# A change to a kernel

A Trainium2 kernel in Tile for eight cores. Each change is traced through the code before it is run; then its result is given, and at the end why.

## The inputs

From the reference program:

~~~python
kernel_name = 'mk_seq_postln_d2_jaxref_r4_6b682e'
~~~

The reference program's inputs, by name, type and shape, before any split over the cores:

~~~text
L0_attn_x: bfloat16 [8, 1024, 256]
L0_attn_qkv_weight: bfloat16 [768, 256]
L0_attn_proj_weight: bfloat16 [256, 256]
L0_attn_proj_bias: bfloat16 [256]
L0_ffn_router_w: bfloat16 [8, 256]
L0_ffn_router_b: bfloat16 [8]
L0_ffn_experts_inter: bfloat16 [7, 256, 1024]
L0_ffn_experts_out: bfloat16 [7, 1024, 256]
L1_attn_W_q: bfloat16 [256, 256]
L1_attn_W_k: bfloat16 [256, 256]
L1_attn_W_v: bfloat16 [256, 256]
L1_attn_b_q: bfloat16 [256]
L1_attn_b_k: bfloat16 [256]
L1_attn_b_v: bfloat16 [256]
L1_ffn_gate: bfloat16 [8, 256]
L1_ffn_corr_bias: bfloat16 [8]
L1_ffn_w1: bfloat16 [8, 128, 128]
L1_ffn_w2: bfloat16 [8, 128, 128]
L1_ffn_fc1_w: bfloat16 [128, 256]
L1_ffn_fc2_w: bfloat16 [256, 128]
L1_ffn_up_w: bfloat16 [1024, 256]
L1_ffn_down_w: bfloat16 [256, 1024]
~~~

## The kernel

This version passes the check below.

~~~python
from contextlib import ExitStack
import numpy as np
import ml_dtypes
import concourse.bass as bass
from concourse import mybir
from concourse.kernels.custom_comms.mesh import tile_mesh_allgather_device, tile_mesh_alltoall_device
from concourse.replica_groups import get_cc_xor_peer_info
GROUPS = [list(range(8))]
F = mybir.ActivationFunctionType
A = mybir.AluOpType
X = mybir.AxisListType.X
F32, BF, F16 = mybir.dt.float32, mybir.dt.bfloat16, mybir.dt.float16
U32 = mybir.dt.uint32
E = mybir.EngineType
CH = ((0, 1), (1, 1), (2, 2), (4, 2), (6, 1), (7, 1))
S = 160
NS = 7 * S
NK = (NS + 127) // 128
CAP = 1024.0
def input_shard_spec():
    return {}
def _consts():
    eye = np.eye(128)
    tri = np.triu(np.ones((128, 128)), 1)
    ones = np.ones((128, 128))
    blk = np.kron(np.eye(16), np.ones((8, 8)))
    blk16 = np.kron(np.eye(16), np.ones((8, 1)))
    iota = np.tile(np.arange(S)[None, :], (128, 1))
    slot = np.full((128, NK), -5.0)
    for k in range(NK):
        for p in range(128):
            s = k * 128 + p
            if s < NS:
                slot[p, k] = s % S
    i8 = np.tile(np.arange(8)[None, :], (128, 1))
    c16 = np.concatenate([eye, tri, ones, iota], 1).astype(np.float16)
    cb = np.concatenate([eye, ones], 1).astype(ml_dtypes.bfloat16)
    c32 = np.concatenate([blk, blk16, slot, i8, np.full((128, 1), 1e-5), np.full((128, 1), 1e-15 / 1024), np.ones((128, 1))], 1).astype(np.float32)
    lt = (np.arange(8)[None, :] < np.arange(8)[:, None]).astype(np.float32)
    return c16, cb, c32, lt
def kernel(tc, ins, outs):
    nc = tc.nc
    c16n, cbn, c32n, ltn = _consts()
    c16d, cbd, c32d, ltd = (nc.inline_tensor(a, name=n) for a, n in ((c16n, "k16"), (cbn, "kbf"), (c32n, "k32"), (ltn, "klt")))
    out = outs[0]
    with (
        tc.sbuf_pool(name="sb", bufs=1) as sb,
        tc.sbuf_pool(name="wk", bufs=2) as wk,
        ExitStack() as late,
        tc.tile_pool(name="dr", bufs=1, space=bass.MemoryType.DRAM) as dr,
        tc.manual_schedule(engines={E.SP}),
        ExitStack() as man,
    ):
        moe, att, psA = ExitStack(), ExitStack(), ExitStack()
        mp = moe.enter_context(tc.sbuf_pool(name="mp", bufs=1))
        x1p = moe.enter_context(tc.sbuf_pool(name="x1p", bufs=1))
        ap = att.enter_context(tc.sbuf_pool(name="ap", bufs=1))
        ps = [psA.enter_context(tc.psum_pool(name="psA", bufs=1))]
        nmm = [8]
        def mm512():
            return ps[0].tile([128, 512], F32, name="mm", bufs=nmm[0])
        def tr16(dt):
            return mm512()[:].bitcast(dt)
        cnt = [0]
        def ev(eng, o, i, func=F.Copy):
            if eng == "a":
                nc.scalar.activation(o, i, func)
            elif func == F.Relu:
                nc.vector.tensor_scalar(o, i, 0.0, None, op0=A.max)
            else:
                nc.vector.tensor_copy(o, i)
        def evac(o, i, func=F.Copy):
            cnt[0] += 1
            ev("a" if cnt[0] % 2 else "v", o, i, func)
        c16 = sb.tile([128, c16n.shape[1]], F16, name="c16")
        cb = sb.tile([128, cbn.shape[1]], BF, name="cb")
        c32 = sb.tile([128, c32n.shape[1]], F32, name="c32")
        lt = sb.tile([128, 8], F32, name="lt")
        eye16, tri16, ones16, iota16 = (c16[:, a:b] for a, b in ((0, 128), (128, 256), (256, 384), (384, 384 + S)))
        eyeb, onesb = cb[:, 0:128], cb[:, 128:256]
        blk, blk16, slotc, i8c = (c32[:, a:b] for a, b in ((0, 128), (128, 144), (144, 144 + NK), (144 + NK, 152 + NK)))
        epsc = c32[:, 152 + NK : 153 + NK]
        epsd = c32[:, 153 + NK : 154 + NK]
        onec = c32[:, 154 + NK : 155 + NK]
        x = ins["L0_attn_x"]
        qkvw = ap.tile([128, 6, 256], BF, name="qkvw")
        qsrc = ins["L0_attn_qkv_weight"].rearrange("(a p) c -> p a c", p=128)
        nc.scalar.dma_start(out=qkvw[:, 2:6], in_=qsrc[:, 2:6])
        nc.sync.dma_start(out=cb[:], in_=cbd[:, :])
        nc.scalar.preload_act_table_set("natural_log_exp_and_others")
        pid = nc.sync.partition_id()
        xb = ap.tile([128, 8, 256], BF, name="xb")
        xsrc = x[bass.ds(pid, 1)].rearrange("o (p t) c -> p (o t) c", t=8)
        for h in range(2):
            nc.sync.dma_start(out=xb[:, 4 * h : 4 * h + 4], in_=xsrc[:, 4 * h : 4 * h + 4])
        xi = sb.tile([128, 8, 256], BF, name="xi")
        xis = x.rearrange("b (j r) c -> j r b c", r=8)[:, bass.ds(pid, 1)].rearrange("j o b c -> j (o b) c")
        nc.scalar.dma_start(out=qkvw[:, 0:2], in_=qsrc[:, 0:2])
        for h in range(2):
            nc.sync.dma_start(out=xi[:, 4 * h : 4 * h + 4], in_=xis[:, 4 * h : 4 * h + 4])
        nc.sync.dma_start(out=c32[:], in_=c32d[:, :])
        nc.sync.dma_start(out=c16[:], in_=c16d[:, :])
        nc.sync.dma_start(out=lt[:], in_=ltd[bass.ds(pid, 1), :].to_broadcast([128, 8]))
        def load(name, shape, src, pool=None):
            t = (pool or sb).tile(shape, BF, name=name)
            nc.sync.dma_start(out=t[:], in_=src[:] if not isinstance(src, bass.AP) else src)
            return t
        projw = load("projw", [128, 2, 256], ins["L0_attn_proj_weight"].rearrange("(a p) c -> p a c", p=128))
        pb = load("pb", [1, 256], ins["L0_attn_proj_bias"].rearrange("(o c) -> o c", o=1))
        rw = load("rw", [8, 256], ins["L0_ffn_router_w"])
        rb = load("rb", [1, 8], ins["L0_ffn_router_b"].rearrange("(o c) -> o c", o=1))
        wi, wo = [], []
        def load_expert(e):
            wi.append(load(f"wi{e}", [128, 2, 1024], ins["L0_ffn_experts_inter"][e].rearrange("(a p) i -> p a i", p=128), mp))
            wo.append(load(f"wo{e}", [128, 8, 256], ins["L0_ffn_experts_out"][e].rearrange("(a p) c -> p a c", p=128), mp))
        load_expert(0)
        def transposes(dst3, blocks, ident, dt, eng=None):
            P = blocks[0].shape[0]
            t = tr16(dt)
            v = t[:, 0 : len(blocks) * P].rearrange("p (n q) -> p n q", q=P)
            for n, b in enumerate(blocks):
                nc.tensor.transpose(v[:, n, :], b, ident)
            (evac if eng is None else (lambda o, i: ev(eng, o, i)))(dst3, v)
        wqkvT = ap.tile([128, 2, 6, 128], BF, name="wqkvT")
        xbT = ap.tile([128, 2, 8, 128], BF, name="xbT")
        xiT = ap.tile([128, 2, 8, 128], BF, name="xiT")
        for c in range(2):
            transposes(wqkvT[:, c, 2:6], [qkvw[:, a, c * 128 : c * 128 + 128] for a in range(2, 6)], eyeb, BF)
        kk = ap.tile([128, 8, 256], BF, name="kk")
        vv = ap.tile([128, 8, 2, 130], BF, name="vv")
        nc.gpsimd.memset(vv[:, :, :, 128:130], 1.0)
        for h in range(2):
            for c in range(2):
                transposes(xbT[:, c, 4 * h : 4 * h + 4], [xb[:, t, c * 128 : c * 128 + 128] for t in range(4 * h, 4 * h + 4)], eyeb, BF)
        vkp = [mm512() for i in range(2)]
        def vk_acc(t):
            for i in range(2):
                nc.tensor.matmul(vkp[i][:, 0:129], lhsT=kk[:, t, i * 128 : i * 128 + 128], rhs=vv[:, t, i, 0:129], start=(t == 0), stop=(t == 7))
        for t in range(8):
            p = mm512()
            for c in range(2):
                nc.tensor.matmul(p[:], lhsT=xbT[:, c, t], rhs=wqkvT[:, c, 2:6].rearrange("p a q -> p (a q)"), start=(c == 0), stop=(c == 1))
            ev("av"[t % 2], kk[:, t], p[:, 0:256], F.Relu)
            ev("av"[t % 2], vv[:, t, :, 0:128], p[:, 256:512].rearrange("p (i q) -> p i q", i=2), F.Relu)
            if t > 1:
                vk_acc(t - 2)
        vk_acc(6)
        vk_acc(7)
        pay = ap.tile([128, 2, 9], F32, name="pay")
        for i in range(2):
            vm = wk.tile([128, 128], F32, name="vm")
            nc.vector.scalar_tensor_tensor(vm[:], vkp[i][:, 0:128], 1.0 / 1024, blk, op0=A.mult, op1=A.mult)
            nc.vector.reduce_sum(pay[:, i, 0:8], vm[:].rearrange("p (h e) -> p e h", e=8), axis=X)
            nc.vector.tensor_scalar(pay[:, i, 8:9], vkp[i][:, 128:129], 1.0 / 1024, None, op0=A.mult)
        vka = ap.tile([128, 16, 9], F32, name="vka")
        tile_mesh_allgather_device(tc, vka[:].rearrange("p (r i) f -> p r (i f)", r=8), pay[:].rearrange("p i f -> p (i f)"), "R p f -> S p R f", replica_groups=GROUPS)
        hold = sb.tile([1, 8], F32, name="hold")
        nc.sync.dma_start(out=hold[:], in_=vka[0:1, 0, 0:8])
        wq = load("wq", [128, 2, 256], ins["L1_attn_W_q"].rearrange("(a p) c -> p a c", p=128))
        wk_ = load("wk_", [128, 2, 256], ins["L1_attn_W_k"].rearrange("(a p) c -> p a c", p=128))
        wv = load("wv", [128, 2, 256], ins["L1_attn_W_v"].rearrange("(a p) c -> p a c", p=128))
        bq = load("bq", [128, 2], ins["L1_attn_b_q"].rearrange("(a p) -> p a", p=128))
        gate = load("gate", [8, 256], ins["L1_ffn_gate"])
        up = load("up", [128, 8, 256], ins["L1_ffn_up_w"].rearrange("(a p) c -> p a c", p=128))
        fc1 = load("fc1", [128, 256], ins["L1_ffn_fc1_w"])
        fc2 = load("fc2", [128, 2, 128], ins["L1_ffn_fc2_w"].rearrange("(a p) l -> p a l", p=128))
        w1 = load("w1", [128, 8, 128], ins["L1_ffn_w1"].rearrange("e i l -> i e l"))
        load_expert(1)
        w2 = load("w2", [128, 8, 128], ins["L1_ffn_w2"].rearrange("e l i -> l e i"))
        down = load("down", [128, 2, 1024], ins["L1_ffn_down_w"].rearrange("(a p) s -> p a s", p=128))
        for e in range(2, 4):
            load_expert(e)
        bv = load("bv", [128, 256], ins["L1_attn_b_v"].rearrange("(o c) -> o c", o=1).to_broadcast([128, 256]))
        cbias = load("cbias", [128, 8], ins["L1_ffn_corr_bias"].rearrange("(o c) -> o c", o=1).to_broadcast([128, 8]))
        for c in range(2):
            transposes(wqkvT[:, c, 0:2], [qkvw[:, a, c * 128 : c * 128 + 128] for a in range(2)], eyeb, BF)
        qT = ap.tile([128, 2, 8, 128], BF, name="qT")
        for h in range(2):
            for c in range(2):
                transposes(xiT[:, c, 4 * h : 4 * h + 4], [xi[:, t, c * 128 : c * 128 + 128] for t in range(4 * h, 4 * h + 4)], eyeb, BF, "a")
        for h in range(2):
            for i in range(2):
                p = mm512()
                for c in range(2):
                    nc.tensor.matmul(p[:], lhsT=wqkvT[:, c, i], rhs=xiT[:, c, 4 * h : 4 * h + 4].rearrange("p a q -> p (a q)"), start=(c == 0), stop=(c == 1))
                ev("a", qT[:, i, 4 * h : 4 * h + 4].rearrange("p a q -> p (a q)"), p[:], F.Relu)
        projT = sb.tile([128, 2, 2, 128], BF, name="projT")
        for c in range(2):
            transposes(projT[:, c], [projw[:, a, c * 128 : c * 128 + 128] for a in range(2)], eyeb, BF, "a")
        rwT = sb.tile([128, 2, 8], BF, name="rwT")
        transposes(rwT[:], [rw[:, c * 128 : c * 128 + 128] for c in range(2)], eyeb[0:8, 0:8], BF, "a")
        vkx = ap.tile([128, 16, 144], F16, name="vkx")
        blk_h = blk16.unsqueeze(1).to_broadcast([128, 16, 16])
        nc.gpsimd.tensor_tensor(vkx[:, :, 128:144], blk_h, vka[:, :, 8:9].to_broadcast([128, 16, 16]), op=A.mult)
        for h in range(4):
            r = slice(4 * h, 4 * h + 4)
            nc.vector.tensor_tensor(
                vkx[:, r, 0:128].rearrange("p r (h e) -> p r h e", e=8),
                vka[:, r, 0:8].unsqueeze(2).to_broadcast([128, 4, 16, 8]),
                blk16.unsqueeze(1).unsqueeze(3).to_broadcast([128, 4, 16, 8]),
                op=A.mult,
            )
        def ln_stats(src, mv):
            st = wk.tile([128, 6], F32, name="st", bufs=4)
            nc.vector.bn_stats(st[:], src)
            nc.vector.bn_aggr(mv, st[:])
        def ln_rstd(mv, n):
            l = wk.tile([128, 8], F32, name="lnl", bufs=4)
            nc.scalar.activation(l[:, 0:n], mv[:, :, 1], F.Ln, bias=epsc)
            nc.scalar.activation(mv[:, :, 1], l[:, 0:n], F.Exp, scale=-0.5)
        def ln_mul(mv):
            nc.vector.scalar_tensor_tensor(mv[:, :, 0], mv[:, :, 0], -1.0, mv[:, :, 1], op0=A.mult, op1=A.mult)
        def ln_fin(mv, n, mid=None):
            ln_rstd(mv, n)
            if mid is not None:
                mid()
            ln_mul(mv)
        def ln_apply(eng, dst, src, mv):
            if eng == "a":
                nc.scalar.activation(dst, src, F.Identity, bias=mv[:, 0:1], scale=mv[:, 1:2])
            else:
                nc.vector.tensor_scalar(dst, src, mv[:, 1:2], mv[:, 0:1], op0=A.mult, op1=A.add)
        pi = ap.tile([128, 8, 256], F16, name="pi")
        rec = ap.tile([128, 8, 32], F32, name="rec")
        lnd = ap.tile([128, 8, 32], F32, name="lnd")
        x1 = sb.tile([128, 8, 256], F16, name="x1")
        piT = ap.tile([128, 2, 8, 128], F16, name="piT")
        mv1 = sb.tile([128, 8, 2], F32, name="mv1")
        x1T = x1p.tile([128, 2, 8, 128], F16, name="x1T")
        lg = sb.tile([128, 8, 8], F32, name="lg")
        v8 = sb.tile([128, 8, 8], F32, name="v8")
        ix8 = sb.tile([128, 8, 8], U32, name="ix8")
        pps = {}
        def l0_a(g):
            ps_ = []
            for b in (2 * g, 2 * g + 1):
                p = mm512()
                for i in range(2):
                    nc.tensor.matmul(p[:, i * 144 : i * 144 + 144], lhsT=qT[:, i, b], rhs=vkx[:, 2 * b + i], start=True, stop=True)
                ps_.append((b, p[:, 0:288].rearrange("p (i n) -> p i n", i=2)))
            for b, pv in ps_:
                nc.scalar.activation(lnd[:, b].rearrange("p (i n) -> p i n", i=2), pv[:, :, 128:144], F.Ln, bias=epsd)
            nc.scalar.activation(rec[:, 2 * g : 2 * g + 2], lnd[:, 2 * g : 2 * g + 2], F.Exp, scale=-1.0)
            for b, pv in ps_:
                nc.vector.tensor_tensor(
                    pi[:, b].rearrange("p (i h e) -> p i h e", i=2, e=8),
                    pv[:, :, 0:128].rearrange("p i (h e) -> p i h e", e=8),
                    rec[:, b].rearrange("p (i h) -> p i h", i=2).unsqueeze(3).to_broadcast([128, 2, 16, 8]),
                    op=A.mult,
                )
        def pair_T(dst, src, g, eng):
            t = tr16(F16)
            v = t[:, 0:512].rearrange("p (c b q) -> p c b q", c=2, b=2)
            for b in range(2):
                for c in range(2):
                    nc.tensor.transpose(v[:, c, b], src[:, 2 * g + b, c * 128 : c * 128 + 128], eye16)
            ev(eng, dst[:, :, 2 * g : 2 * g + 2], v)
        def l0_c(g):
            pps[g] = []
            for b in (2 * g, 2 * g + 1):
                p = mm512()
                for c in range(2):
                    nc.tensor.matmul(p[:, 0:256], lhsT=piT[:, c, b], rhs=projT[:, c].rearrange("p a q -> p (a q)"), start=(c == 0), stop=False)
                nc.tensor.matmul(p[:, 0:256], lhsT=onesb[0:1, :], rhs=pb[:], start=False, stop=False)
                nc.tensor.matmul(p[:, 0:256], lhsT=eyeb, rhs=xi[:, b], start=False, stop=True)
                pps[g].append((b, p))
            sts = [wk.tile([128, 6], F32, name="st", bufs=4) for k in range(2)]
            for st, (b, p) in zip(sts, pps[g]):
                nc.vector.bn_stats(st[:], p[:, 0:256])
            for st, (b, p) in zip(sts, pps[g]):
                nc.vector.bn_aggr(mv1[:, b], st[:])
            ln_rstd(mv1[:, 2 * g : 2 * g + 2], 2)
        def l0_d(g):
            ln_mul(mv1[:, 2 * g : 2 * g + 2])
            for b, p in pps[g]:
                ln_apply("a", x1[:, b], p[:, 0:256], mv1[:, b])
        def l0_f(g):
            p = mm512()
            for k in range(2):
                b = 2 * g + k
                for c in range(2):
                    nc.tensor.matmul(p[:, k * 8 : k * 8 + 8], lhsT=x1T[:, c, b], rhs=rwT[:, c], start=(c == 0), stop=False)
                nc.tensor.matmul(p[:, k * 8 : k * 8 + 8], lhsT=onesb[0:1, :], rhs=rb[:], start=False, stop=True)
            nc.vector.tensor_copy(lg[:, 2 * g : 2 * g + 2].rearrange("p a b -> p (a b)"), p[:, 0:16])
            for b in (2 * g, 2 * g + 1):
                nc.vector.max(v8[:, b], lg[:, b])
            for b in (2 * g, 2 * g + 1):
                nc.vector.max_index(ix8[:, b], v8[:, b], lg[:, b])
        man.enter_context(tc.manual_schedule(engines={E.PE, E.Activation, E.DVE}))
        wqT = sb.tile([128, 2, 2, 128], BF, name="wqT")
        wkT = sb.tile([128, 2, 2, 128], BF, name="wkT")
        def prep_qk():
            for c in range(2):
                transposes(wqT[:, c], [wq[:, a, c * 128 : c * 128 + 128] for a in range(2)], eyeb, BF, "a")
                transposes(wkT[:, c], [wk_[:, a, c * 128 : c * 128 + 128] for a in range(2)], eyeb, BF, "a")
        M = sb.tile([128, 2, 256], F16, name="M")
        u = sb.tile([128, 2], F32, name="u")
        def prep_M():
            for a in range(2):
                p = mm512()
                for c in range(2):
                    nc.tensor.matmul(p[:, 0:256], lhsT=wqT[:, c, a], rhs=wkT[:, c].rearrange("p a q -> p (a q)"), start=(c == 0), stop=(c == 1))
                nc.scalar.activation(M[:, a], p[:, 0:256], F.Copy, scale=1.0 / 16)
                p = mm512()
                for c in range(2):
                    nc.tensor.matmul(p[:, 0:1], lhsT=wkT[:, c, a], rhs=bq[:, c : c + 1], start=(c == 0), stop=(c == 1))
                nc.scalar.activation(u[:, a : a + 1], p[:, 0:1], F.Copy, scale=1.0 / 16)
        gateT = sb.tile([128, 2, 8], BF, name="gateT")
        w1T = sb.tile([128, 8, 128], BF, name="w1T")
        w2T = sb.tile([128, 8, 128], BF, name="w2T")
        fc1T = sb.tile([128, 2, 128], BF, name="fc1T")
        fc2T = sb.tile([128, 2, 128], BF, name="fc2T")
        upT = sb.tile([128, 2, 8, 128], BF, name="upT")
        downT = sb.tile([128, 8, 2, 128], BF, name="downT")
        fills = [
            prep_qk,
            lambda: transposes(gateT[:], [gate[:, c * 128 : c * 128 + 128] for c in range(2)], eyeb[0:8, 0:8], BF, "a"),
            lambda: transposes(fc1T[:], [fc1[:, c * 128 : c * 128 + 128] for c in range(2)], eyeb, BF, "a"),
            lambda: transposes(fc2T[:], [fc2[:, a] for a in range(2)], eyeb, BF, "a"),
            lambda: transposes(upT[:, 0], [up[:, a, 0:128] for a in range(8)], eyeb, BF, "a"),
            lambda: transposes(upT[:, 1], [up[:, a, 128:256] for a in range(8)], eyeb, BF, "a"),
            lambda: transposes(w1T[:], [w1[:, e] for e in range(8)], eyeb, BF, "a"),
            lambda: transposes(w2T[:], [w2[:, e] for e in range(8)], eyeb, BF, "a"),
            lambda: transposes(downT[:, 0:4].rearrange("p k a q -> p (k a) q"), [down[:, a, k * 128 : k * 128 + 128] for k in range(4) for a in range(2)], eyeb, BF, "a"),
            lambda: transposes(downT[:, 4:8].rearrange("p k a q -> p (k a) q"), [down[:, a, k * 128 : k * 128 + 128] for k in range(4, 8) for a in range(2)], eyeb, BF, "a"),
        ]
        def fill(n=1):
            for f in fills[:n]:
                f()
            del fills[:n]
        stages = dict(
            A=l0_a,
            B=lambda g: pair_T(piT, pi, g, "a"),
            C=l0_c,
            D=l0_d,
            E=lambda g: pair_T(x1T, x1, g, "v"),
            F=l0_f,
            W=lambda g: fill(),
        )
        for step in "A0 A1 A2 B0 A3 B1 C0 B2 C1 D0 B3 C2 E0 D1 C3 F0 E1 D2 F1 E2 D3 F2 E3 F3".split():
            stages[step[0]](int(step[1]))
        att.close()
        gp = moe.enter_context(tc.sbuf_pool(name="gp", bufs=1, reuse_waits="tile"))
        B88 = [128, 8, 8]
        sh = sb.tile(B88, F32, name="sh")
        nc.vector.tensor_tensor(sh[:], lg[:], v8[:, :, 0:1].to_broadcast(B88), op=A.subtract)
        ex = sb.tile(B88, F32, name="ex")
        nc.scalar.activation(ex[:], sh[:], F.Exp)
        fill(6)
        i8b = i8c.unsqueeze(1).to_broadcast(B88)
        m0 = sb.tile(B88, F32, name="m0")
        nc.vector.tensor_tensor(m0[:], i8b, ix8[:, :, 0:1].to_broadcast(B88), op=A.is_equal)
        m1 = sb.tile(B88, F32, name="m1")
        nc.vector.tensor_tensor(m1[:], i8b, ix8[:, :, 1:2].to_broadcast(B88), op=A.is_equal)
        nc.vector.tensor_tensor(m0[:], m0[:], m1[:], op=A.add)
        nc.vector.tensor_tensor(m0[:], m0[:], ex[:], op=A.mult)
        mk = sb.tile(B88, F16, name="mk")
        nc.vector.tensor_scalar(mk[:], m0[:], 0.0, None, op0=A.is_gt)
        sm = sb.tile([128, 8], F32, name="sm")
        nc.vector.reduce_sum(sm[:], ex[:], axis=X)
        rs = sb.tile([128, 8], F32, name="rs")
        nc.vector.reciprocal(rs[:], sm[:])
        ws = sb.tile(B88, F32, name="ws")
        nc.vector.tensor_tensor(ws[:], m0[:], rs[:].unsqueeze(2).to_broadcast(B88), op=A.mult)
        mka = sb.tile([128, 8, 64], F16, name="mka")
        tile_mesh_allgather_device(tc, mka[:], mk[:].rearrange("p a b -> p (a b)"), "R p f -> S p R f", replica_groups=GROUPS)
        nc.sync.dma_start(out=hold[:], in_=mka[0:1, 0, 0:16].bitcast(F32))
        for e in range(4, 7):
            load_expert(e)
        def prefix(p, m3, extra):
            nc.tensor.matmul(p[:, 0:64], lhsT=tri16, rhs=m3.rearrange("p a b -> p (a b)"), start=True, stop=False)
            for b in range(7):
                nc.tensor.matmul(
                    p[:, 8 * (b + 1) : 64], lhsT=ones16, rhs=m3[:, b : b + 1].to_broadcast([128, 7 - b, 8]), start=False, stop=(b == 6 and extra is None)
                )
            if extra is not None:
                nc.tensor.matmul(p[:, 0:64], lhsT=eye16, rhs=extra.rearrange("p a b -> p (a b)"), start=False, stop=True)
        lrp = mm512()
        prefix(lrp, mk[:], None)
        lr = sb.tile(B88, F32, name="lr")
        lrp3 = lrp[:, 0:64].rearrange("p (a b) -> p a b", b=8)
        nc.vector.scalar_tensor_tensor(lr[:], lrp3, 1.0, mk[:], op0=A.add, op1=A.mult)
        nc.vector.tensor_scalar(lr[:], lr[:], -1.0, None, op0=A.add)
        nw = sb.tile([128, 8], F32, name="nw")
        G = gp.tile([128, 8, NS], F16, name="G")
        xgT = gp.tile([128, 2, NS], F16, name="xgT")
        def build_G(e):
            for b in range(8):
                nc.vector.tensor_scalar(
                    G[:, b, e * S : e * S + S], iota16, lr[:, b, e : e + 1], ws[:, b, e : e + 1], op0=A.is_equal, op1=A.mult
                )
        def gather(e):
            p = mm512()
            for c in range(2):
                for b in range(8):
                    nc.tensor.matmul(p[:, c * S : c * S + S], lhsT=x1[:, b, c * 128 : c * 128 + 128], rhs=G[:, b, e * S : e * S + S], start=(b == 0), stop=(b == 7))
            ev("a", xgT[:, :, e * S : e * S + S], p[:, 0 : 2 * S].rearrange("p (c s) -> p c s", c=2))
        x1n = gp.tile([128, 8, 256], F16, name="x1n")
        wov = sb.tile([128, 8, 7], F32, name="wov")
        lrk = sb.tile(B88, F16, name="lrk")
        ovm = sb.tile([128, 8, 7], F16, name="ovm")
        ovi = sb.tile([1, 8], mybir.dt.int32, name="ovi")
        def r2(b):
            return G[:, b, 512:1024].bitcast(F32)
        def extra(e):
            for h in range(2):
                for i in range(8):
                    p = mm512()
                    for c in range(2):
                        nc.tensor.matmul(p[:], lhsT=wi[e][:, c, i * 128 : i * 128 + 128], rhs=x1T[:, c, 4 * h : 4 * h + 4].rearrange("p a q -> p (a q)"), start=(c == 0), stop=(c == 1))
                    ev("v", G[:, i, 0:512], p[:], F.Relu)
                for b in range(4 * h, 4 * h + 4):
                    p = mm512()
                    for i in range(8):
                        q = b % 4 * 128
                        nc.tensor.matmul(p[:, 0:256], lhsT=G[:, i, q : q + 128], rhs=wo[e][:, i], start=(i == 0), stop=(i == 7))
                    nc.vector.scalar_tensor_tensor(r2(b), p[:, 0:256], wov[:, b, e : e + 1], r2(b), op0=A.mult, op1=A.add)
        msum = sb.tile(B88, F16, name="msum")
        msl = sb.tile(B88, F16, name="msl")
        mkl = sb.tile([128, 8, 64], F16, name="mkl")
        def positions():
            nc.vector.tensor_tensor(mkl[:], mka[:], lt[:].unsqueeze(2).to_broadcast([128, 8, 64]), op=A.mult)
            with nc.allow_low_precision("counts up to 8 are exact"):
                nc.vector.reduce_sum(msum[:].rearrange("p a b -> p (a b)"), mka[:].rearrange("p r f -> p f r"), axis=X)
                nc.vector.reduce_sum(msl[:].rearrange("p a b -> p (a b)"), mkl[:].rearrange("p r f -> p f r"), axis=X)
        def positions_b():
            posp = mm512()
            prefix(posp, msum[:], msl[:])
            kp = sb.tile(B88, F32, name="kp")
            nc.vector.scalar_tensor_tensor(kp[:], posp[:, 0:64].rearrange("p (a b) -> p a b", b=8), CAP, mk[:], op0=A.is_lt, op1=A.mult)
            nc.vector.scalar_tensor_tensor(kp[:], lr[:], 1.0, kp[:], op0=A.add, op1=A.mult)
            nc.vector.tensor_scalar(lrk[:], kp[:], -1.0, None, op0=A.add)
            nc.vector.tensor_scalar(nw[:], ws[:, :, 7], 1.0, None, op0=A.add)
            for b in range(8):
                nc.gpsimd.tensor_scalar(x1n[:, b], x1[:, b], nw[:, b : b + 1], None, op0=A.mult)
            nc.vector.scalar_tensor_tensor(wov[:], lrk[:, :, 0:7], float(S), ws[:, :, 0:7], op0=A.is_ge, op1=A.mult)
            nc.vector.tensor_scalar(ovm[:], wov[:], 0.0, None, op0=A.is_gt)
        def positions_c():
            tp = tr16(F16)
            nc.tensor.transpose(tp[0:64, 0:128], lrk[:].rearrange("p a b -> p (a b)"), eye16)
            lrT = sb.tile([64, 128], F16, name="lrT")
            nc.vector.tensor_copy(lrT[:], tp[0:64, 0:128])
            lrd = dr.tile([8, 8, 128], F16, name="lrd")
            nc.sync.dma_start(out=lrd[:].rearrange("e b j -> b e j"), in_=lrT[:])
            nc.gpsimd.memset(GT[:, NK - 1], -1.0)
            for e in range(7):
                s = e * S
                while s < e * S + S:
                    k, p0 = divmod(s, 128)
                    n = min(128 - p0, e * S + S - s)
                    nc.sync.dma_start(out=GT[p0 : p0 + n, k], in_=lrd[e].rearrange("b j -> (b j)").unsqueeze(0).to_broadcast([n, 1024]))
                    s += n
        def overflow():
            op_ = mm512()
            nc.tensor.matmul(op_[0:1, 0:56], lhsT=ones16[:, 0:1], rhs=ovm[:].rearrange("p a b -> p (a b)"), start=True, stop=True)
            ove = sb.tile([1, 8], F32, name="ove")
            nc.vector.reduce_sum(ove[:, 0:7], op_[0:1, 0:56].rearrange("p (a b) -> p b a", b=7), axis=X)
            nc.vector.reduce_sum(ove[:, 7:8], ove[:, 0:7], axis=X)
            nc.vector.tensor_scalar(ove[:], ove[:], 1.0, None, op0=A.min)
            nc.vector.tensor_copy(ovi[:], ove[:])
        GT = gp.tile([128, NK, 1024], F16, name="GT")
        oT = gp.tile([128, 2, NK * 128], F16, name="oT")
        nc.gpsimd.memset(oT[:, :, NS:], 0.0)
        og = gp.tile([128, NK, 2, 128], F16, name="og")
        hTs = {}
        def exp_up(e):
            hT = wk.tile([128, 8, S], F16, name="hT", bufs=3)
            for n_, g in enumerate(((0, 1, 2), (3, 4, 5), (6, 7))):
                p = mm512()
                for n, i in enumerate(g):
                    for c in range(2):
                        nc.tensor.matmul(p[:, n * S : n * S + S], lhsT=wi[e][:, c, i * 128 : i * 128 + 128], rhs=xgT[:, c, e * S : e * S + S], start=(c == 0), stop=(c == 1))
                ev("a", hT[:, g[0] : g[-1] + 1].rearrange("p a s -> p (a s)"), p[:, 0 : len(g) * S], F.Relu)
            hTs[e] = hT
        def exp_down(e):
            p = mm512()
            for c in range(2):
                for i in range(8):
                    nc.tensor.matmul(p[:, c * S : c * S + S], lhsT=wo[e][:, i, c * 128 : c * 128 + 128], rhs=hTs[e][:, i], start=(i == 0), stop=(i == 7))
            ev("a", oT[:, :, e * S : e * S + S], p[:, 0 : 2 * S].rearrange("p (c s) -> p c s", c=2))
        def ogt(k0, k1):
            transposes(og[:, k0:k1].rearrange("p k c q -> p (k c) q"), [oT[:, c, k * 128 : k * 128 + 128] for k in range(k0, k1) for c in range(2)], eye16, F16)
        build_G(0)
        gather(0)
        build_G(1)
        fill(1)
        prep_M()
        gather(1)
        busy = (E.PE, E.DVE)
        exp_up(0)
        for e in range(1, 7):
            if e + 1 < 7:
                build_G(e + 1)
                gather(e + 1)
            if e == 1:
                positions()
            if e == 2:
                positions_b()
            if e == 3:
                positions_c()
            if e == 4:
                overflow()
            exp_up(e)
            exp_down(e - 1)
            if e >= 5:
                for k in (3 * e - 15, 3 * e - 14, 3 * e - 13):
                    nc.vector.tensor_scalar(GT[:, k], GT[:, k], slotc[:, k : k + 1], None, op0=A.is_equal)
            if e == 5:
                ogt(0, 4)
        exp_down(6)
        for k in range(6, NK):
            nc.vector.tensor_scalar(GT[:, k], GT[:, k], slotc[:, k : k + 1], None, op0=A.is_equal)
        ogt(4, 7)
        ogt(7, 9)
        x2 = sb.tile([128, 8, 256], F16, name="x2")
        mv2 = sb.tile([128, 8, 2], F32, name="mv2")
        pend = None
        for b in range(8):
            p = mm512()
            for k in range(NK):
                nc.tensor.matmul(p[:, 0:256], lhsT=GT[:, k, b * 128 : b * 128 + 128], rhs=og[:, k].rearrange("p c q -> p (c q)"), start=(k == 0), stop=(k == NK - 1))
            nc.vector.tensor_tensor(r2(b), x1n[:, b], p[:, 0:256], op=A.add)
            ln_stats(r2(b), mv2[:, b])
            if pend is not None:
                ln_mul(mv2[:, pend : pend + 2])
                for k in (pend, pend + 1):
                    ln_apply("a", x2[:, k], r2(k), mv2[:, k])
                pend = None
            if b % 2:
                ln_rstd(mv2[:, b - 1 : b + 1], 2)
                pend = b - 1
        ln_mul(mv2[:, 6:8])
        for k in (6, 7):
            ln_apply("a", x2[:, k], r2(k), mv2[:, k])
        fill(3)
        over = nc.values_load(ovi[0:1, 7:8], engines=busy, min_val=0, max_val=1)
        for arm in tc.Switch({g: over for g in busy}, n=2):
            if arm:
                for e in range(7):
                    one = nc.values_load(ovi[0:1, e : e + 1], engines=busy, min_val=0, max_val=1)
                    for inner in tc.Switch({g: one for g in busy}, n=2):
                        if inner:
                            extra(e)
                for b in range(8):
                    ln_stats(r2(b), mv2[:, b])
                nc.vector.tensor_scalar(mv2[:, :, 1], mv2[:, :, 1], 1e-5, -0.5, op0=A.add, op1=A.pow)
                for b in range(8):
                    nc.vector.tensor_scalar(x2[:, b], r2(b), mv2[:, b, 0:1], mv2[:, b, 1:2], op0=A.subtract, op1=A.mult)
        xa = sb.tile([128, 8, 256], F16, name="xa")
        tile_mesh_alltoall_device(tc, xa[:], x2[:], replica_groups=GROUPS)
        moe.close()
        psA.close()
        fp = late.enter_context(tc.sbuf_pool(name="fp", bufs=1, reuse_waits="tile"))
        psB = late
        ps[0] = psB.enter_context(tc.psum_pool(name="psB", bufs=1, reuse_waits="tile"))
        every = [fp.tile([128, 7, n, 256], BF, name=f"every{g}") for g, (t0, n) in enumerate(CH)]
        nmm[0] = 4
        xaT = fp.tile([128, 2, 8, 128], F16, name="xaT")
        for h in range(2):
            for c in range(2):
                transposes(xaT[:, c, 4 * h : 4 * h + 4], [xa[:, t, c * 128 : c * 128 + 128] for t in range(4 * h, 4 * h + 4)], eye16, F16, "av"[c])
        def half(t3, c, h):
            return t3[:, c, 4 * h : 4 * h + 4].rearrange("p a q -> p (a q)")
        def big():
            return ps[0].tile([128, 1024], F32, name="S", bufs=2)
        gT = fp.tile([128, 2, 8, 128], F16, name="gT")
        def make_g(h):
            for a in range(2):
                p = mm512()
                for c in range(2):
                    nc.tensor.matmul(p[:], lhsT=M[:, c, a * 128 : a * 128 + 128], rhs=half(xaT, c, h), start=(c == 0), stop=(c == 1))
                if a:
                    nc.vector.tensor_scalar(half(gT, a, h), p[:], u[:, a : a + 1], None, op0=A.add)
                else:
                    nc.scalar.activation(half(gT, a, h), p[:], F.Identity, bias=u[:, a : a + 1])
        xav = fp.tile([128, 8, 256], F32, name="xav")
        for t in range(8):
            nc.gpsimd.tensor_tensor(xav[:, t], xa[:, t], bv[:], op=A.add)
        V = fp.tile([128, 8, 256], F16, name="V")
        x3 = fp.tile([128, 8, 256], F16, name="x3")
        x3T = fp.tile([128, 2, 8, 128], F16, name="x3T")
        mv3 = sb.tile([128, 8, 2], F32, name="mv3")
        st3 = {}
        def att_S(t):
            p = big()
            for h in range(2):
                for c in range(2):
                    nc.tensor.matmul(p[:, h * 512 : h * 512 + 512], lhsT=gT[:, c, t], rhs=half(xaT, c, h), start=(c == 0), stop=(c == 1))
            mx = wk.tile([128, 1], F32, name="mx", bufs=4)
            st3[t] = (p, mx)
        def att_M(t):
            p, mx = st3[t]
            nc.vector.reduce_max(mx[:], p[:], axis=X, negate=True)
        def att_E(t):
            p, mx = st3[t]
            P = fp.tile([128, 8, 128], F16, name="P", bufs=3)
            rsum = wk.tile([128, 1], F32, name="rsum", bufs=4)
            nc.scalar.activation(P[:].rearrange("p a q -> p (a q)"), p[:], F.Exp, bias=mx[:], accum_out=rsum[:])
            st3[t] = [P, rsum]
        def att_T(t):
            tt = tr16(F16)
            v = tt.rearrange("p (n q) -> p n q", q=128)
            for k in range(8):
                nc.tensor.transpose(v[:, k], st3[t][0][:, k], eye16)
            st3[t].append(v)
        def att_P(t):
            PT = fp.tile([128, 8, 128], F16, name="PT", bufs=2)
            ev("a", PT[:], st3[t][2])
            st3[t] = [PT, st3[t][1]]
        def att_V(t):
            PT, rsum = st3[t]
            rinv = wk.tile([128, 1], F32, name="rinv", bufs=4)
            nc.vector.reciprocal(rinv[:], rsum[:])
            p = mm512()
            for k in range(8):
                nc.tensor.matmul(p[:, 0:256], lhsT=PT[:, k], rhs=V[:, k], start=(k == 0), stop=(k == 7))
            r = wk.tile([128, 256], F32, name="r", bufs=4)
            nc.vector.scalar_tensor_tensor(r[:], p[:, 0:256], rinv[:], xav[:, t], op0=A.mult, op1=A.add)
            st3[t] = r
        def att_B(t):
            st = wk.tile([128, 6], F32, name="st", bufs=4)
            nc.vector.bn_stats(st[:], st3[t][:])
            return st
        def att_A(t):
            nc.vector.bn_aggr(mv3[:, t], att_B(t)[:])
        def att_L(t):
            l = wk.tile([128, 1], F32, name="l3", bufs=4)
            nc.scalar.activation(l[:], mv3[:, t, 1:2], F.Ln, bias=epsc)
            nc.scalar.activation(l[:], l[:], F.Exp, scale=-0.5)
            nc.gpsimd.tensor_scalar(x3[:, t], st3[t][:], mv3[:, t, 0:1], l[:], op0=A.subtract, op1=A.mult)
        def att_X(t):
            transposes(x3T[:, :, t], [x3[:, t, c * 128 : c * 128 + 128] for c in range(2)], eye16, F16, "v")
        def make_V(t):
            p = mm512()
            for k in range(2):
                for c in range(2):
                    nc.tensor.matmul(p[:, k * 256 : k * 256 + 256], lhsT=xaT[:, c, t + k], rhs=wv[:, c], start=(c == 0), stop=(c == 1))
            ev("a", V[:, t : t + 2].rearrange("p a q -> p (a q)"), p[:])
        wdB = [fp.tile([128, 8, 512], F16, name=f"wdB{h}") for h in range(2)]
        def gate_steps(h):
            B4 = [128, 4, 8]
            V_ = nc.vector
            def tile_(n, shape, dt=F32):
                return wk.tile(shape, dt, name=n, bufs=2)
            p = mm512()
            for t in range(4):
                for c in range(2):
                    nc.tensor.matmul(p[:, t * 8 : t * 8 + 8], lhsT=x3T[:, c, 4 * h + t], rhs=gateT[:, c], start=(c == 0), stop=(c == 1))
            e1 = tile_("e1", [128, 32])
            e2 = tile_("e2", [128, 32])
            nc.scalar.activation(e2[:], p[:, 0:32], F.Abs)
            nc.scalar.activation(e1[:], p[:, 0:32], F.Relu, scale=-1.0)
            nc.scalar.activation(e2[:], e2[:], F.Exp, scale=-1.0)
            nc.scalar.activation(e2[:], e2[:], F.Ln, bias=onec)
            yield
            V_.tensor_tensor(e1[:], e1[:], e2[:], op=A.add)
            sc = tile_("sc", B4)
            nc.scalar.activation(sc[:].rearrange("p a b -> p (a b)"), e1[:], F.Exp, scale=-1.0)
            yield
            sf = tile_("sf", B4)
            V_.tensor_tensor(sf[:], sc[:], cbias[:].unsqueeze(1).to_broadcast(B4), op=A.add)
            sg = sf[:].rearrange("p a (g k) -> p (a g) k", k=4)
            hi = tile_("hi", [128, 8, 2])
            lo = tile_("lo", [128, 8, 2])
            V_.tensor_tensor(hi[:], sg[:, :, 0:2], sg[:, :, 2:4], op=A.max)
            V_.tensor_tensor(lo[:], sg[:, :, 0:2], sg[:, :, 2:4], op=A.add)
            t1 = tile_("t1", [128, 8])
            t2 = tile_("t2", [128, 8])
            V_.tensor_tensor(t1[:], hi[:, :, 0], hi[:, :, 1], op=A.add)
            V_.tensor_tensor(t2[:], lo[:, :, 0], lo[:, :, 1], op=A.max)
            V_.tensor_tensor(t1[:], t1[:], t2[:], op=A.max)
            yield
            gs = t1[:].rearrange("p (a g) -> p a g", g=2)
            gm = tile_("gm", [128, 4, 2])
            V_.tensor_tensor(gm[:, :, 0], gs[:, :, 0], gs[:, :, 1], op=A.is_ge)
            V_.tensor_tensor(gm[:, :, 1], gs[:, :, 0], gs[:, :, 1], op=A.is_lt)
            V_.tensor_tensor(sg, sg, gm[:].rearrange("p a g -> p (a g)").unsqueeze(2).to_broadcast([128, 8, 4]), op=A.mult)
            v8b = tile_("v8b", B4)
            ix8b = tile_("ix8b", B4, U32)
            for t in range(4):
                V_.max(v8b[:, t], sf[:, t])
            yield
            for t in range(4):
                V_.max_index(ix8b[:, t], v8b[:, t], sf[:, t])
            yield
            i8b4 = i8c.unsqueeze(1).to_broadcast(B4)
            g0 = tile_("g0", B4)
            g1 = tile_("g1", B4)
            V_.tensor_tensor(g0[:], i8b4, ix8b[:, :, 0:1].to_broadcast(B4), op=A.is_equal)
            V_.tensor_tensor(g1[:], i8b4, ix8b[:, :, 1:2].to_broadcast(B4), op=A.is_equal)
            V_.tensor_tensor(g0[:], g0[:], g1[:], op=A.add)
            V_.tensor_tensor(g0[:], g0[:], sc[:], op=A.mult)
            yield
            gsum = tile_("gsum", [128, 4])
            V_.reduce_sum(gsum[:], g0[:], axis=X)
            V_.tensor_scalar(gsum[:], gsum[:], 1e-20, None, op0=A.add)
            V_.reciprocal(gsum[:], gsum[:])
            wd = tile_("wd", B4, F16)
            V_.tensor_tensor(wd[:], g0[:], gsum[:].unsqueeze(2).to_broadcast(B4), op=A.mult)
            yield
            tp = tr16(F16)
            nc.tensor.transpose(tp[0:32, 0:128], wd[:].rearrange("p a b -> p (a b)"), eye16)
            wdT = wk.tile([32, 128], F16, name="wdT")
            V_.tensor_copy(wdT[:], tp[0:32, 0:128])
            wdd = dr.tile([8, 4, 128], F16, name=f"wdd{h}")
            nc.sync.dma_start(out=wdd[:].rearrange("e b j -> b e j"), in_=wdT[:])
            nc.sync.dma_start(out=wdB[h][:], in_=wdd[:].rearrange("e b j -> e (b j)").unsqueeze(0).to_broadcast([128, 8, 512]))
            yield
        hs = fp.tile([128, 8, 1024], BF, name="hs")
        latT = sb.tile([128, 1024], F16, name="latT")
        cT = sb.tile([128, 1024], BF, name="cT")
        y = fp.tile([128, 8, 256], BF, name="y")
        mv4 = sb.tile([128, 8, 2], F32, name="mv4")
        acc, ras = [None, None], [None, None]
        def lat(h):
            p = mm512()
            for c in range(2):
                nc.tensor.matmul(p[:], lhsT=fc1T[:, c], rhs=half(x3T, c, h), start=(c == 0), stop=(c == 1))
            ev("a", latT[:, h * 512 : h * 512 + 512], p[:])
        def square(o, i, n):
            if n == 2:
                nc.gpsimd.tensor_tensor(o[:, 0], i[:, 0], i[:, 0], op=A.mult)
                nc.vector.tensor_tensor(o[:, 1], i[:, 1], i[:, 1], op=A.mult)
            else:
                nc.vector.tensor_tensor(o, i, i, op=A.mult)
        def U(h, s0, n=2):
            p = big() if n == 2 else mm512()
            for k in range(n):
                for c in range(2):
                    nc.tensor.matmul(p[:, k * 512 : k * 512 + 512], lhsT=upT[:, c, s0 + k], rhs=half(x3T, c, h), start=(c == 0), stop=(c == 1))
            hv = hs[:, s0 : s0 + n, h * 512 : h * 512 + 512]
            nc.scalar.activation(hv, p[:].rearrange("p (n q) -> p n q", q=512), F.Relu)
        def SU(h, s0, n=2):
            hv = hs[:, s0 : s0 + n, h * 512 : h * 512 + 512]
            square(hv, hv, n)
        def D(h, t):
            if t == 0:
                acc[h] = [None, None]
            if t % 2 == 0:
                acc[h][t // 2] = mm512()[:].rearrange("p (a q) -> p a q", q=256)
            for s in range(8):
                q = (4 * h + t) * 128
                nc.tensor.matmul(acc[h][t // 2][:, t % 2], lhsT=hs[:, s, q : q + 128], rhs=downT[:, s].rearrange("p a q -> p (a q)"), start=(s == 0 and t % 2 == 0), stop=False, skip_group_check=True)
        def R(h, e0, n=2):
            if e0 == 0:
                ras[h] = (fp.tile([128, 8, 512], BF, name="ra", bufs=1), fp.tile([128, 8, 512], BF, name=f"rq{h}"))
            ra, rq = ras[h]
            p = big() if n == 2 else mm512()
            for k in range(n):
                nc.tensor.matmul(p[:, k * 512 : k * 512 + 512], lhsT=w1T[:, e0 + k], rhs=latT[:, h * 512 : h * 512 + 512], start=True, stop=True)
            nc.scalar.activation(ra[:, e0 : e0 + n], p[:].rearrange("p (n q) -> p n q", q=512), F.Relu)
        def SR(h, e0, n=2):
            ra, rq = ras[h]
            nc.vector.tensor_tensor(rq[:, e0 : e0 + n], ra[:, e0 : e0 + n], ra[:, e0 : e0 + n], op=A.mult)
        def routed_w(h, es=(0, 2, 4, 6)):
            rq = ras[h][1]
            for e in es:
                nc.vector.tensor_tensor(rq[:, e : e + 2], rq[:, e : e + 2], wdB[h][:, e : e + 2], op=A.mult)
        def routed_down(h):
            p = big()[:, 0:512]
            for n, e in enumerate(range(8)):
                nc.tensor.matmul(p, lhsT=w2T[:, e], rhs=ras[h][1][:, e], start=(n == 0), stop=(n == 7))
            ev("a", cT[:, h * 512 : h * 512 + 512], p)
        r4 = {}
        def finish(t0, mid=(None, None)):
            h = t0 // 4
            for t in range(t0, t0 + 4):
                nc.tensor.matmul(acc[h][t % 4 // 2][:, t % 2], lhsT=cT[:, t * 128 : t * 128 + 128], rhs=fc2T[:].rearrange("p a q -> p (a q)"), start=False, stop=False, skip_group_check=True)
                nc.tensor.matmul(acc[h][t % 4 // 2][:, t % 2], lhsT=eye16, rhs=x3[:, t], start=False, stop=True, skip_group_check=True)
            for t in range(t0, t0 + 4, 2):
                st = [wk.tile([128, 6], F32, name="st", bufs=4) for k in range(2)]
                for k in range(2):
                    nc.vector.bn_stats(st[k][:], acc[h][t % 4 // 2][:, k])
                for k in range(2):
                    nc.vector.bn_aggr(mv4[:, t + k], st[k][:])
                ln_fin(mv4[:, t : t + 2], 2, mid[t % 4 // 2])
                for k in range(2):
                    ln_apply("a", y[:, t + k], acc[h][t % 4 // 2][:, k], mv4[:, t + k])
        def send(g):
            t0, n = CH[g]
            for arm in tc.SwitchCoreId([E.Pool], n=128):
                r = arm.logical % 8
                if r:
                    to = get_cc_xor_peer_info(arm.logical, r, node_id_4=arm.node_id_4)
                    cc.remote_dma(every[g][:, r - 1], y[:, t0 : t0 + n], remote_sem=cc.sems[g], pid=to.peer_pid, routing_id=to.peer_routing_id, dma_engine_mask=to.peer_dma_mask)
                elif g == 0:
                    cc.wait_entry_barrier(synchronizes=[e[:] for e in every])
        def receive(g):
            for arm in tc.SwitchCoreId([E.Pool], n=128):
                if arm.logical % 8 == 0:
                    inc = sum(bin(get_cc_xor_peer_info(arm.logical + q, q, node_id_4=arm.node_id_4).peer_dma_mask).count("1") for q in range(1, 8))
                    cc.wait_inc(cc.sems[g], inc, acquire=[every[g][:]])
        with (
            tc.manual_schedule(engines={E.Pool}),
            tc.collective(replica_groups=GROUPS, shared_outs=[e[:] for e in every], sems=len(CH)) as cc,
        ):
            make_g(0)
            att_S(0)
            att_M(0)
            for t in range(0, 8):
                st = None
                if 0 <= t - 1 < 8:
                    att_T(t - 1)
                if t < 7:
                    att_S(t + 1)
                if t < 8:
                    att_E(t)
                if t == 1:
                    make_g(1)
                if t < 2:
                    make_V(4 * t)
                    make_V(4 * t + 2)
                if 0 <= t - 2 < 8:
                    att_V(t - 2)
                if 0 <= t - 3 < 8:
                    att_L(t - 3)
                if 0 <= t - 4 < 8:
                    att_X(t - 4)
                if 0 <= t - 2 < 8:
                    st = att_B(t - 2)
                if t < 7:
                    att_M(t + 1)
                if st is not None:
                    nc.vector.bn_aggr(mv3[:, t - 2], st[:])
                if 0 <= t - 1 < 8:
                    att_P(t - 1)
            att_T(7)
            att_V(6)
            att_L(5)
            att_X(4)
            att_A(6)
            att_P(7)
            g0 = gate_steps(0)
            next(g0)
            att_L(6)
            U(0, 0)
            next(g0)
            att_V(7)
            att_A(7)
            att_X(5)
            U(0, 2)
            att_L(7)
            SU(0, 0)
            next(g0)
            U(0, 4)
            att_X(6)
            SU(0, 2)
            next(g0)
            next(g0)
            U(0, 6)
            next(g0)
            lat(0)
            R(0, 0)
            att_X(7)
            g1 = gate_steps(1)
            next(g1)
            next(g0)
            R(0, 2)
            next(g1)
            next(g0)
            lat(1)
            SU(0, 4)
            next(g1)
            R(0, 4)
            next(g1)
            SU(0, 6)
            R(0, 6)
            next(g1)
            SR(0, 0)
            next(g1)
            U(1, 0)
            next(g1)
            SR(0, 2)
            U(1, 2)
            D(0, 0)
            next(g1)
            SR(0, 4)
            SU(1, 0)
            U(1, 4)
            D(0, 1)
            SR(0, 6)
            routed_w(0, (0, 2))
            SU(1, 2)
            U(1, 6)
            D(0, 2)
            routed_w(0, (4, 6))
            SU(1, 4)
            R(1, 0)
            D(0, 3)
            SU(1, 6)
            R(1, 2)
            SR(1, 0)
            R(1, 4)
            routed_down(0)
            SR(1, 2)
            R(1, 6)
            SR(1, 4)
            D(1, 0)
            routed_w(1, (0,))
            SR(1, 6)
            finish(0, (lambda: routed_w(1, (2,)), lambda: routed_w(1, (4,))))
            routed_w(1, (6,))
            for g in range(3):
                send(g)
                receive(g)
            D(1, 1)
            D(1, 2)
            D(1, 3)
            routed_down(1)
            finish(4)
            for g in range(3, len(CH)):
                send(g)
                receive(g)
            for r in tc.Switch({E.SP: pid}, n=8):
                if r == 0:
                    for g, (t0, n) in enumerate(CH):
                        o = out.rearrange("b (j r) c -> j b r c", r=8)[:, :, t0 : t0 + n]
                        nc.sync.dma_start(out=o[:, 0], in_=y[:, t0 : t0 + n])
                        nc.sync.dma_start(out=o[:, 1:8], in_=every[g][:])
~~~

## The check

Each version is built for the chip and then run in the instruction-level simulator with its race detector on. The run must end, and the outputs must be finite and agree with the reference within bounds. A version can fail by a data race, a semaphore race, a deadlock, NaN or inf, wrong values, a read of memory that it has not written, or a refusal by the build. The simulator fills memory that was never written with NaN and refuses most reads of bytes that still belong to an earlier tile. Tile gives a tile its slot at its first write; tiles of one tag take their slots in the order in which the code first writes them, while other ready work may be reordered; a deadlock over slots is found when the kernel is built.

## Change 1, to the kernel above

~~~diff
--- before.py
+++ after.py
@@ -543,7 +543,19 @@
                             extra(e)
                 for b in range(8):
                     ln_stats(r2(b), mv2[:, b])
-                nc.vector.tensor_scalar(mv2[:, :, 1], mv2[:, :, 1], 1e-5, -0.5, op0=A.add, op1=A.pow)
+                vv = wk.tile([128, 8], F32, name="nwu", bufs=1)
+                y = wk.tile([128, 8], F32, name="nwy", bufs=1)
+                z = wk.tile([128, 8], F32, name="nwz", bufs=1)
+                I32 = mybir.dt.int32
+                nc.vector.tensor_scalar(vv[:], mv2[:, :, 1], 1e-5, None, op0=A.add)
+                nc.vector.tensor_scalar(z[:].bitcast(I32), vv[:].bitcast(I32), 1, None, op0=A.logical_shift_right)
+                nc.vector.tensor_scalar(y[:].bitcast(I32), z[:].bitcast(I32), -1.0, float(0x5F3759DF), op0=A.mult, op1=A.add)
+                for _ in range(4):
+                    nc.vector.tensor_tensor(z[:], y[:], y[:], op=A.mult)
+                    nc.vector.tensor_tensor(z[:], z[:], vv[:], op=A.mult)
+                    nc.vector.tensor_scalar(z[:], z[:], -0.5, 1.5, op0=A.mult, op1=A.add)
+                    nc.vector.tensor_tensor(y[:], y[:], z[:], op=A.mult)
+                nc.vector.tensor_copy(mv2[:, :, 1], y[:])
                 for b in range(8):
                     nc.vector.tensor_scalar(x2[:, b], r2(b), mv2[:, b, 0:1], mv2[:, b, 1:2], op0=A.subtract, op1=A.mult)
         xa = sb.tile([128, 8, 256], F16, name="xa")
@@ -558,7 +570,7 @@
         xaT = fp.tile([128, 2, 8, 128], F16, name="xaT")
         for h in range(2):
             for c in range(2):
-                transposes(xaT[:, c, 4 * h : 4 * h + 4], [xa[:, t, c * 128 : c * 128 + 128] for t in range(4 * h, 4 * h + 4)], eye16, F16, "av"[c])
+                transposes(xaT[:, c, 4 * h : 4 * h + 4], [xa[:, t, c * 128 : c * 128 + 128] for t in range(4 * h, 4 * h + 4)], eye16, F16, "aa"[c])
         def half(t3, c, h):
             return t3[:, c, 4 * h : 4 * h + 4].rearrange("p a q -> p (a q)")
         def big():
@@ -569,7 +581,7 @@
                 p = mm512()
                 for c in range(2):
                     nc.tensor.matmul(p[:], lhsT=M[:, c, a * 128 : a * 128 + 128], rhs=half(xaT, c, h), start=(c == 0), stop=(c == 1))
-                if a:
+                if a and h:
                     nc.vector.tensor_scalar(half(gT, a, h), p[:], u[:, a : a + 1], None, op0=A.add)
                 else:
                     nc.scalar.activation(half(gT, a, h), p[:], F.Identity, bias=u[:, a : a + 1])
~~~

### Trace

1. The diff has three hunks.
 - Hunk 1, inside the overflow arm: the single `tensor_scalar(... op0=A.add, op1=A.pow)` on `mv2[:, :, 1]` becomes a chain on DVE with three new `wk` tiles, tags `nwu`, `nwy`, `nwz`, each `[128, 8]` F32, `bufs=1`. The Python names are `vv`, `y`, `z`.
 - Hunk 2: the evacuation of the `xaT` transposes uses `"aa"[c]` in place of `"av"[c]`, so PSUM tag `mm` is read by ScalarE for both values of c.
 - Hunk 3: in `make_g`, `if a and h:` replaces `if a:`, so the tile a=1, h=0 is evacuated on ScalarE with bias `u[:, 1:2]`.

2. Python names first. Does `vv` break an earlier closure? `vk_acc` reads `vv` from the enclosing scope, but its last calls, `vk_acc(6)` and `vk_acc(7)`, run long before the arm is built. Does `y` break a later one? `finish` and `send` read `y`, but `y = fp.tile([128, 8, 256], BF, name="y")` rebinds it before either is called. `z` and `I32` have no other reader in the printed code. `for _ in range(4)` shadows nothing. The names are clean.

3. Who writes the new tiles before each read? `vv` is written in full by `tensor_scalar(vv[:], mv2[:, :, 1], 1e-5, None, op0=A.add)`, whose source was filled by the eight `ln_stats(r2(b), mv2[:, b])` just above. `z` is written in full by the shift from `vv`. `y` is written in full from `z`. The loop reads `y` and `vv`, overwrites `z`, then `y`. The last line copies `y` into `mv2[:, :, 1]`, which the final eight `tensor_scalar` lines read. No byte is read before a write.

4. Are those same-engine dependencies ordered? The Trainium skill (VectorE) warns that the drain alone does not make a same-engine read-after-write safe and that a semaphore is needed. All operands here are tiles, and tile access tracking generates the waits; `bitcast` views still name the same tile. The arm has no `tile_critical` around it, so nothing switches that off. The in-place `z` and `y` updates use identical element addresses for input and output, so they are not partially overlapping.

5. Operand legality. All tiles are in SBUF and start at partition 0. The shift `A.logical_shift_right` runs with int32 input and output and an integer immediate 1; the skill's page on DVE scalar operands states that logical shifts are exact on the 32-bit lane and that an immediate is a raw pattern there. The second operation is None, so no arithmetic operation is mixed into the bit-vector instruction. The next line is arithmetic on int32 in and out, which converts to fp32 inside. Mixed dtypes already appear in the kernel, for example `ix8` U32 against F32 and `ovi` int32. No rule in the skill forbids the form.

6. Are the numbers right? Take variance 1.0. `vv` is about 1.00001, bits near 0x3F800054; shifted right, 0x1FC0002A, about 5.33e8. This is above 2^24, so fp32 rounds it to a multiple of 32. The constant 0x5F3759DF, about 1.6e9, rounds to a multiple of 128. The difference is near 0x3F7759B5, about 1.06e9, with an error of around 100 units out of the 2^23 in a binade, near 1e-5 relative. That is a fine seed: y0 is about 0.966. First trip: z = 0.933, times vv 0.933, then 1.5 - 0.467 = 1.033, y = 0.9985. The second gives about 0.999997, and the third and fourth settle at fp32 accuracy. The last copy stores 1/sqrt(var + eps), what `pow` with -0.5 gave. With variance near 0, `vv` is 1e-5 and stays positive, so no NaN arises.

7. Does the arm hold any new engine? `tc.Switch({g: over for g in busy}, n=2)` covers PE and DVE, and every added line is `nc.vector`. So the chain stays on a branching engine. Allocation inside the arm is an existing pattern: `ln_stats` takes `st` from `wk` there, and `extra` takes `mm`. Each new tag has one slot and one tile, built once, so no slot can be awaited from another tile. The growth is 3 × 32 = 96 bytes per partition, small enough to skip the space sum.

8. Hunk 2. Each of the four `transposes` calls takes one `mm` slot of four (`nmm[0] = 4`), writes `v` with 4 × 128 F16 columns, and `ev("a", ...)` runs `activation(o, i, F.Copy)` into `xaT` F16. ScalarE may read PSUM of any dtype. Could ScalarE and PE form a cycle? The order per engine is the written one: PE transposes 0 to 3, ACT copies 0 to 3, each copy waiting only for its own transposes. The next `mm` tile, in `make_g(0)`, waits for copy 0 on ACT, which waits for nothing later. No cycle is formed.

9. Hunk 3. For h=0: a=0 and a=1 both take `activation(half(gT, a, 0), p[:], F.Identity, bias=u[:, a : a + 1])`. `u[:, 1:2]` is F32 `[128, 1]`, written in `prep_M` for a=1. The result p + u equals the old add. For h=1: a=0 on ACT, a=1 on DVE, as before. `att_S(0)` needs `gT[:, 0..1, 0]`; both come from ACT now, earlier in written order than `att_E(0)`. `att_M(0)` on DVE then waits for PE only. The waits that went with the removed DVE operations are derived from accesses, so the new readers carry their own.

10. PSUM bank sharing: does an ACT read meet a PE write in one bank? Each `mm` tile fills a 2 KiB bank by itself, and the tile is released only after its ACT reader. The new pool `psB` with `reuse_waits="tile"` waits on the earlier tiles' accessors, whichever engine does the new evacuation. This closes too.

11. Weighing: hunks 2 and 3 only move evacuations to ScalarE. The riskiest new access is the int32 `bitcast` pair of `tensor_scalar` lines, whose acceptance by the builder is the only thing not settled by printed code; their arithmetic closes with the four Newton trips and `tensor_copy(mv2[:, :, 1], y[:])`. The forecast is a pass, with a build refusal as the remaining risk.

Verdict before the run: it passes the check (chance of passing: 84 in 100).

### Result

The version passed the check.

## Why change 1 passed

A near version read memory that it had not written, or went out of bounds:

~~~text
concourse.bass_interp.WorkerFailure: Worker process crashed during simulation: 1 (exit code 1), 2 (exit code 1), 4 (exit code 1), 5 (exit code 1), 7 (exit code 1), 8 (exit code 1)
Worker 1 raised RuntimeError: Attempt to read data for sbuf tensor nwu_2622 (id: 147) accessed memory that's uninitialized
(The other workers' errors are in this exception's `raised`, and on stderr.)
~~~

From that version to this one:

~~~diff
--- before.py
+++ after.py
@@ -544,14 +544,14 @@
                 for b in range(8):
                     ln_stats(r2(b), mv2[:, b])
-                u = wk.tile([128, 8], F32, name="nwu", bufs=1)
+                vv = wk.tile([128, 8], F32, name="nwu", bufs=1)
                 y = wk.tile([128, 8], F32, name="nwy", bufs=1)
                 z = wk.tile([128, 8], F32, name="nwz", bufs=1)
                 I32 = mybir.dt.int32
-                nc.vector.tensor_scalar(u[:], mv2[:, :, 1], 1e-5, None, op0=A.add)
-                nc.vector.tensor_scalar(z[:].bitcast(I32), u[:].bitcast(I32), 1, None, op0=A.logical_shift_right)
+                nc.vector.tensor_scalar(vv[:], mv2[:, :, 1], 1e-5, None, op0=A.add)
+                nc.vector.tensor_scalar(z[:].bitcast(I32), vv[:].bitcast(I32), 1, None, op0=A.logical_shift_right)
                 nc.vector.tensor_scalar(y[:].bitcast(I32), z[:].bitcast(I32), -1.0, float(0x5F3759DF), op0=A.mult, op1=A.add)
                 for _ in range(4):
                     nc.vector.tensor_tensor(z[:], y[:], y[:], op=A.mult)
-                    nc.vector.tensor_tensor(z[:], z[:], u[:], op=A.mult)
+                    nc.vector.tensor_tensor(z[:], z[:], vv[:], op=A.mult)
                     nc.vector.tensor_scalar(z[:], z[:], -0.5, 1.5, op0=A.mult, op1=A.add)
                     nc.vector.tensor_tensor(y[:], y[:], z[:], op=A.mult)
@@ -571,5 +571,5 @@
         for h in range(2):
             for c in range(2):
-                transposes(xaT[:, c, 4 * h : 4 * h + 4], [xa[:, t, c * 128 : c * 128 + 128] for t in range(4 * h, 4 * h + 4)], eye16, F16, "av"[c])
+                transposes(xaT[:, c, 4 * h : 4 * h + 4], [xa[:, t, c * 128 : c * 128 + 128] for t in range(4 * h, 4 * h + 4)], eye16, F16, "aa"[c])
         def half(t3, c, h):
             return t3[:, c, 4 * h : 4 * h + 4].rearrange("p a q -> p (a q)")
@@ -582,5 +582,5 @@
                 for c in range(2):
                     nc.tensor.matmul(p[:], lhsT=M[:, c, a * 128 : a * 128 + 128], rhs=half(xaT, c, h), start=(c == 0), stop=(c == 1))
-                if a:
+                if a and h:
                     nc.vector.tensor_scalar(half(gT, a, h), p[:], u[:, a : a + 1], None, op0=A.add)
                 else:
~~~

The place most likely to break is a Python name. The arm of `tc.Switch` is chosen at run time, but its Python body runs once while the kernel is built, so any name bound there is rebound for all later code. `make_g` is defined afterwards and reads `u[:, a : a + 1]`, the bias that `prep_M` wrote into `u = sb.tile([128, 2], F32, name="u")`.

The near version wrote `u = wk.tile([128, 8], F32, name="nwu", bufs=1)` in the arm. `make_g` then took its bias from that tile on every core, although only the arm writes it. The slice fits the shape, so the build accepted it. The message names `nwu_2622` as uninitialized, which matches that read; that the six listed workers skipped the arm is likely, not printed. A core that took the arm would have read variances as bias (not run).

Here the line is `vv = wk.tile([128, 8], F32, name="nwu", bufs=1)`, so `u` stays the tile of `prep_M`. The reused names are harmless: the earlier `vv` has its last reader in `vk_acc(7)`, and `y` is bound again by `y = fp.tile(...)` before `finish` or `send` is called. The deciding rule comes from the code (Python scope) and the message.

On a chip. No chip run of this version is shown, and a pass in the simulator leaves that open.

The trace in hindsight. The forecast was right. Step 2 decided it, by following each rebound name to its readers; step 9 ties `u` to `prep_M`, though neither says that `u` was the name at risk.

Step 6 is false in two values: "y = 0.9985" and "about 0.999997". From 0x3F7759B5, y0 is 0.96621 and its square 0.93357; the factor is 1.0332, so y is about 0.9983. The second trip gives about 0.999991, against a target of 0.999995. The conclusion stands, since two more trips follow.

The result settles the open doubt of step 11: the builder accepts the int32 `bitcast` lines. Whether any core's run took the arm is not shown.

To carry over. When a change binds a Python name inside a runtime arm, check every closure called later that reads the same name: the binding takes effect at build time even on cores that skip the arm.
